# A change to a kernel

A Trainium2 kernel in raw Bass. Each change is traced through the code before it is run; then its result is given, and at the end why.

## The inputs

The reference program's inputs, by name, type and shape:

~~~text
dense_ctx: float32 [512, 16]
ids: int32 [512, 39]
tbl_0: float32 [1250, 16]
tbl_1: float32 [125000, 16]
tbl_2: float32 [1000, 16]
tbl_3: float32 [1000, 16]
tbl_4: float32 [1000, 16]
tbl_5: float32 [125000, 16]
tbl_6: float32 [1250, 16]
tbl_7: float32 [12500, 16]
tbl_8: float32 [125000, 16]
tbl_9: float32 [1250, 16]
tbl_10: float32 [1250, 16]
tbl_11: float32 [1000, 16]
tbl_12: float32 [1000, 16]
tbl_13: float32 [1000, 16]
tbl_14: float32 [1000, 16]
tbl_15: float32 [12500, 16]
tbl_16: float32 [1250, 16]
tbl_17: float32 [125000, 16]
tbl_18: float32 [12500, 16]
tbl_19: float32 [12500, 16]
tbl_20: float32 [12500, 16]
tbl_21: float32 [12500, 16]
tbl_22: float32 [1000, 16]
tbl_23: float32 [125000, 16]
tbl_24: float32 [125000, 16]
tbl_25: float32 [12500, 16]
tbl_26: float32 [12500, 16]
tbl_27: float32 [1000, 16]
tbl_28: float32 [1250, 16]
tbl_29: float32 [1250, 16]
tbl_30: float32 [12500, 16]
tbl_31: float32 [1250, 16]
tbl_32: float32 [1000, 16]
tbl_33: float32 [1250, 16]
tbl_34: float32 [1000, 16]
tbl_35: float32 [125000, 16]
tbl_36: float32 [1000, 16]
tbl_37: float32 [125000, 16]
tbl_38: float32 [1000, 16]
W_top1: float32 [400, 512]
b_top1: float32 [512]
W_top2: float32 [512, 256]
b_top2: float32 [256]
W_top3: float32 [256, 1]
L0_rec_f0: float32 [1521, 128]
L0_rec_f1: float32 [4992, 128]
L0_rec_f2: float32 [4992, 128]
~~~

## The kernel

This version passes the check below. Parts that the changes do not touch are left out, as marked.

~~~python
from contextlib import ExitStack
import numpy as np
import concourse.bass as bass
from concourse import mybir
from concourse.alu_op_type import AluOpType as ALU
F32 = mybir.dt.float32
F32R = mybir.dt.float32r
I32 = mybir.dt.int32
ACT = mybir.ActivationFunctionType
AX_X = mybir.AxisListType.X
FIELDS = 39
EMB = 16
BATCH = 512
MAPS = 128
P = 128
SAMPLES = P // EMB
TILES = 4
CHUNKS = 4
GROUPS = BATCH // P
GROUP_TILES = TILES * CHUNKS
CHUNK = TILES * P
CHUNK_SAMPLES = TILES * SAMPLES
SHIFTS = (FIELDS + 1) // 2
SHIFT0 = FIELDS - SHIFTS + 1
PAIRS = SHIFTS * FIELDS
CROSS = PAIRS - FIELDS
BLOCK_SHIFTS = P // FIELDS
BLOCK = BLOCK_SHIFTS * FIELDS
PAIR_BLOCKS = -(-SHIFTS // BLOCK_SHIFTS)
def block_shifts(k):
    return range(BLOCK_SHIFTS * k, min(BLOCK_SHIFTS * (k + 1), SHIFTS))
def block_rows(k):
    return len(block_shifts(k)) * FIELDS
BANK_FIELDS = 4
BANKS = -(-FIELDS // BANK_FIELDS)
RING = 5
ACT_BANKS = (0, 2, 3, 5, 6, 8, 9)
DVE_BANKS = (1, 4, 7)
assert sorted(ACT_BANKS + DVE_BANKS) == list(range(BANKS))
def bank_fields(j):
    return range(BANK_FIELDS * j, min(BANK_FIELDS * (j + 1), FIELDS))
ACT_SLOT = {f: n for n, f in enumerate(f for j in ACT_BANKS for f in bank_fields(j))}
DVE_ORDER = [f for j in DVE_BANKS for f in bank_fields(j)]
SLOTS = len(ACT_SLOT) + 2
POS_HIGH = {4 + 4 * k: k for k in range(PAIR_BLOCKS)}
POS_LOW = {6 + 4 * k: k for k in range(PAIR_BLOCKS)}
POS_CROSS1 = {10 + 4 * k: k for k in range(PAIR_BLOCKS)}
POS_C1_HIGH = 35
POS_C1_LOW = 37
POS_TILE_T = 5
POS_ROWS = 28
POS_FIELD_T = (30, 32, 34, 36)
POOL_PAIRS = ((0, 1, 2), (3, 4), (5, 6), ())
POOL_LOWS = ((0, 1), (2, 3), (4, 5), (6,))
POOL_LOW_CHUNKS = (0, 1)
POS_POOLED = 9
STEP_CROSS3 = 17
CROSS3_BANKS = (3, 4, 5, 6, 7, 8)
STEP_TOWER = 18
FIRST = 4
GATHER_STEPS = 7
MLP1 = 512
MLP2 = 256
DENSE = 16
K_MLP1 = 3
def at(group, per_group, const):
    return group * per_group + const
def cin_program(nc, ids, tables, dense_t, w0_a, w0_b, w1, w2, wt1, bt1, wt2, bt2, wt3, out):
    with ExitStack() as ctx:
        def sb(name, shape, dt=F32):
            return ctx.enter_context(nc.sbuf_tensor(name, shape, dt))
        def sem(name):
            return ctx.enter_context(nc.semaphore(name))
        prod = ctx.enter_context(nc.psum_tensor("prod", [P, RING, 512], F32))
        aux = ctx.enter_context(nc.psum_tensor("aux", [P, 512], F32))
        mid = ctx.enter_context(nc.psum_tensor("mid", [P, 512], F32))
        pool_ps = ctx.enter_context(nc.psum_tensor("pool_ps", [P, 512], F32))
        ids_sb = sb("ids_sb", [P, FIELDS], I32)
        rows = sb("rows", [P, 2 * FIELDS, EMB])
        x_field = sb("x_field", [2 * FIELDS, P * EMB])
        x_col = sb("x_col", [P, CHUNKS, TILES, FIELDS])
        pair_one = sb("pair_one", [BLOCK, CHUNK])
        pairs = sb("pairs", [BLOCK, PAIR_BLOCKS, CHUNK])
        pair_h = sb("pair_h", [BLOCK, PAIR_BLOCKS, CHUNK], F32R)
        pair_l = sb("pair_l", [BLOCK, PAIR_BLOCKS, CHUNK], F32R)
        w0_h = sb("w0_h", [BLOCK, PAIR_BLOCKS, MAPS], F32R)
        w0_l = sb("w0_l", [BLOCK, PAIR_BLOCKS, MAPS], F32R)
        w1_h = sb("w1_h", [P, FIELDS * MAPS], F32R)
        w1_l = sb("w1_l", [P, FIELDS * MAPS], F32R)
        w2_sb = sb("w2_sb", [P, FIELDS * MAPS])
        c1_h = sb("c1_h", [P, 2, CHUNK], F32R)
        c1_l = sb("c1_l", [P, 2, CHUNK], F32R)
        terms = sb("terms", [P, 2, SLOTS, MAPS])
# ... lines 94 to 113 left out
        w1_raw = pooled[:, :, :].rearrange("p f b -> p (f b)")[:, 0:FIELDS * MAPS]
        w0_a_raw = terms[:, 0, 0:PAIR_BLOCKS, :]
        w0_b_raw = terms[:, 0, PAIR_BLOCKS:2 * PAIR_BLOCKS, :]
        w0_sum = terms[:, 0, 2 * PAIR_BLOCKS:3 * PAIR_BLOCKS, :]
        ids_loaded = sem("ids_loaded")
        w0_loaded = sem("w0_loaded")
        w1_loaded = sem("w1_loaded")
# ... lines 121 to 124 left out
        consts_step = sem("consts_step")
        consts_ready = sem("consts_ready")
        w0_zeroed = sem("w0_zeroed")
        w0_summed = sem("w0_summed")
        w0_high = sem("w0_high")
        w0_ready = sem("w0_ready")
        w1_high = sem("w1_high")
        w1_ready = sem("w1_ready")
        field_t_ready = sem("field_t_ready")
        field_t_copied = sem("field_t_copied")
        tile_t_ready = sem("tile_t_ready")
        x_col_ready = sem("x_col_ready")
        one_loaded = sem("one_loaded")
        other_loaded = [sem(f"other_loaded_{k}") for k in range(PAIR_BLOCKS)]
        x_field_read = sem("x_field_read")
        first_pairs_ready = sem("first_pairs_ready")
        first_pairs_low = sem("first_pairs_low")
        pairs_ready = sem("pairs_ready")
        pair_high = sem("pair_high")
        pool_pair_low = sem("pool_pair_low")
        dve_pair_low = sem("dve_pair_low")
        cross1_ready = sem("cross1_ready")
        c1_high = sem("c1_high")
        c1_low = sem("c1_low")
# ... lines 149 to 167 left out
        def act_count(group, t, n):
            return at(group, len(ACT_BANKS) * GROUP_TILES, len(ACT_BANKS) * t + n)
        def dve_count(group, t, n):
            return at(group, len(DVE_ORDER) * GROUP_TILES, len(DVE_ORDER) * t + n)
        def tile_count(group, t, per_tile=1):
            return at(group, per_tile * GROUP_TILES, per_tile * t)
        def chunk_count(group, c, per_chunk=1):
            return at(group, per_chunk * CHUNKS, per_chunk * c)
        def is_first(group, c):
            return isinstance(group, int) and group == 0 and c == 0
        def wait_pairs(eng, group, c, k):
            if is_first(group, c):
                eng.wait_ge(first_pairs_ready, k + 1)
            else:
                eng.wait_ge(pairs_ready, chunk_count(group, c, PAIR_BLOCKS) + (k + 1 - PAIR_BLOCKS))
        def pool_makes_low(c):
            return c % CHUNKS in POOL_LOW_CHUNKS
        def wait_pair_low(eng, group, c, k):
            if is_first(group, c):
                eng.wait_ge(first_pairs_low, k + 1)
                return
            q, per_group = c % CHUNKS, len(POOL_LOW_CHUNKS) * PAIR_BLOCKS
            done = c // CHUNKS * per_group + k + 1
            if pool_makes_low(c):
                eng.wait_ge(pool_pair_low, at(group, per_group, done + POOL_LOW_CHUNKS.index(q) * PAIR_BLOCKS - PAIR_BLOCKS))
            else:
                eng.wait_ge(dve_pair_low, at(group, per_group, done + (q - len(POOL_LOW_CHUNKS)) * PAIR_BLOCKS))
        def make_pairs(ns, k, done):
            n = block_rows(k)
            ns.tensor_tensor(pairs[0:n, k, :], pairs[0:n, k, :], pair_one[0:n, :], ALU.mult).then_inc(done, 1)
        def make_pair_low(ns, k, done):
            n = block_rows(k)
            ns.tensor_tensor(pair_l[0:n, k, :], pairs[0:n, k, :], pair_h[0:n, k, :].bitcast(F32),
                             ALU.subtract).then_inc(done, 1)
        def run(step, eng, before):
            before()
            for t in range(FIRST):
                step(0, t)
            with eng.Fori(0, GROUPS - 1) as group:
                for t in range(FIRST, FIRST + GROUP_TILES):
                    step(group, t)
            for t in range(FIRST, GROUP_TILES):
                step(GROUPS - 1, t)
        def is_last(group):
            return isinstance(group, int) and group == GROUPS - 1
        def is_start(group, t):
            return isinstance(group, int) and group == 0 and t == 0
        block = ctx.enter_context(nc.Block())
        @block.sync
        def _(sp):
            sp.dma_start(ids_sb[:, :], ids[0:P, :]).then_inc(ids_loaded, 16)
            full, rest = (PAIR_BLOCKS - 1) * BLOCK, block_rows(PAIR_BLOCKS - 1)
            sp.dma_start(w0_a_raw[0:BLOCK, 0:PAIR_BLOCKS - 1, :],
                         w0_a[0:full, :].rearrange("(k p) m -> p k m", p=BLOCK)).then_inc(w0_loaded, 16)
            sp.dma_start(w0_a_raw[0:rest, PAIR_BLOCKS - 1, :], w0_a[full:PAIRS, :]).then_inc(w0_loaded, 16)
            sp.dma_start(w0_b_raw[0:BLOCK, 0:PAIR_BLOCKS - 1, :],
                         w0_b[0:full, :].rearrange("(k p) m -> p k m", p=BLOCK)).then_inc(w0_loaded, 16)
            sp.wait_ge(w0_zeroed, 1)
            sp.dma_start(w0_b_raw[0:CROSS - full, PAIR_BLOCKS - 1, :], w0_b[full:CROSS, :]).then_inc(w0_loaded, 16)
            sp.dma_start(w1_raw.rearrange("g (f m) -> g f m", m=MAPS),
                         w1.rearrange("(f g) m -> g f m", g=MAPS)).then_inc(w1_loaded, 16)
            sp.dma_start(w2_sb[:, :].rearrange("g (f m) -> g f m", m=MAPS),
                         w2.rearrange("(f g) m -> g f m", g=MAPS)).then_inc(w2_loaded, 16)
            sp.dma_start(wt1_sb[:, :, :], wt1[0:K_MLP1 * P, :].rearrange("(k p) m -> p k m", p=P)).then_inc(tower_loaded, 16)
            sp.dma_start(wt1_d[:, :], wt1[K_MLP1 * P:, :]).then_inc(tower_loaded, 16)
            sp.dma_start(wt2_sb[:, :, :], wt2.rearrange("(k p) m -> p k m", p=P)).then_inc(tower_loaded, 16)
            sp.dma_start(wt3_sb[:, :], wt3).then_inc(tower_loaded, 16)
            sp.dma_start(bt1_sb[:, :], bt1).then_inc(tower_loaded, 16)
            sp.dma_start(bt2_sb[:, :], bt2).then_inc(tower_loaded, 16)
            sp.dma_start(dense_sb[:, :], dense_t).then_inc(tower_loaded, 16)
            def spread_fields(group, c):
                cols = slice((c % CHUNKS) * CHUNK, (c % CHUNKS + 1) * CHUNK)
                if not is_first(group, c):
                    wait_pairs(sp, group, c - 1, PAIR_BLOCKS - 1)
                if c % CHUNKS == 0:
                    sp.wait_ge(field_t_copied, at(group, len(POS_FIELD_T), (c // CHUNKS + 1) * len(POS_FIELD_T)))
                for r in range(BLOCK_SHIFTS):
                    sp.dma_start(pair_one[r * FIELDS:(r + 1) * FIELDS, :],
                                 x_field[0:FIELDS, cols]).then_inc(one_loaded, 16)
                for k in range(PAIR_BLOCKS):
                    if not is_first(group, c):
                        wait_pair_low(sp, group, c - 1, k)
                    for r, t in enumerate(block_shifts(k)):
                        sp.dma_start(pairs[r * FIELDS:(r + 1) * FIELDS, k, :],
                                     x_field[SHIFT0 + t:SHIFT0 + t + FIELDS, cols]).then_inc(other_loaded[k], 16)
            def wait_spread(group, c):
                sp.wait_ge(one_loaded, chunk_count(group, c + 1, 16 * BLOCK_SHIFTS))
                for k in range(PAIR_BLOCKS):
                    sp.wait_ge(other_loaded[k], chunk_count(group, c + 1, 16 * len(block_shifts(k))))
            spread_fields(0, 0)
            spread_fields(0, 1)
            with sp.Fori(0, GROUPS - 1) as group:
                sp.wait_ge(rows_loaded, at(group, 16 * FIELDS, 16 * FIELDS))
                sp.dma_start(ids_sb[:, :], ids[bass.ds(group * P + P, P), :]).then_inc(ids_loaded, 16)
                for c in range(2, CHUNKS):
                    spread_fields(group, c)
                wait_spread(group, CHUNKS - 1)
                sp.sem_inc(x_field_read, 1)
                for c in range(CHUNKS, CHUNKS + 2):
                    spread_fields(group, c)
            for c in range(2, CHUNKS):
                spread_fields(GROUPS - 1, c)
            sp.wait_ge(y_saved, GROUPS)
            sp.dma_start(out, y_sb[:, :]).then_inc(y_stored, 16)
            sp.wait_ge(y_stored, 16)
        @block.gpsimd
        def _(pool):
            def gather(fields):
                for f in fields:
                    nc.gpsimd.indirect_dma_start(
                        rows[:, f, :], None, tables[f],
                        bass.IndirectOffsetOnAxis(ap=ids_sb[:, f:f + 1], axis=0)).then_inc(rows_loaded, 16)
            def products(group, c, k):
                if k == 0:
                    pool.wait_ge(one_loaded, chunk_count(group, c + 1, 16 * BLOCK_SHIFTS))
                pool.wait_ge(other_loaded[k], chunk_count(group, c + 1, 16 * len(block_shifts(k))))
                make_pairs(nc.gpsimd, k, pairs_ready)
            def lows(group, c, k):
                wait_pairs(pool, group, c, k)
                pool.wait_ge(pair_high, chunk_count(group, c, PAIR_BLOCKS) + (k + 1))
                if k == 0:
                    pool.wait_ge(cross1_ready, chunk_count(group, c))
                make_pair_low(nc.gpsimd, k, pool_pair_low)
            def before():
                nc.gpsimd.memset(ident[:, :], 0.0).then_inc(consts_step, 1)
                nc.gpsimd.memset(own[:, :], 1.0).then_inc(consts_step, 1)
                pool.wait_ge(consts_step, 2)
                nc.gpsimd.affine_select(out=ident[:, :], in_=ident[:, :], compare_op=ALU.not_equal, fill=1.0,
                                        base=0, pattern=[[-1, P]], channel_multiplier=1)
                nc.gpsimd.affine_select(out=own[:, :], in_=own[:, :], compare_op=ALU.is_ge, fill=0.0,
                                        base=0, pattern=[[-EMB, SAMPLES]], channel_multiplier=1).then_inc(consts_step, 1)
                pool.wait_ge(consts_step, 3)
                nc.gpsimd.affine_select(out=own[:, :], in_=own[:, :], compare_op=ALU.is_ge, fill=0.0,
                                        base=EMB - 1, pattern=[[EMB, SAMPLES]], channel_multiplier=-1).then_inc(consts_step, 1)
                pool.wait_ge(consts_step, 4)
                nc.gpsimd.tensor_copy(x_diag[:, :, :, FIELDS],
                                      own[:, :].unsqueeze(1).broadcast_to([P, 2, SAMPLES])).then_inc(consts_ready, 1)
                pool.wait_ge(ids_loaded, 16)
                gather(range(FIELDS))
            per_step = -(-FIELDS // GATHER_STEPS)
            def step(group, t):
                c, i = t // TILES, t % TILES
                gathers = FIRST <= t < FIRST + GATHER_STEPS and not is_last(group)
                if gathers and t == FIRST:
                    pool.wait_ge(ids_loaded, at(group, 16, 32))
                    pool.wait_ge(field_t_ready, at(group, len(POS_FIELD_T), len(POS_FIELD_T)))
                pool.wait_ge(x_col_ready, chunk_count(group, c + 1))
                if not (isinstance(group, int) and group == 0 and t < 2):
                    pool.wait_ge(pool_ready, tile_count(group, t - 1))
                nc.gpsimd.tensor_tensor(
                    x_diag[:, t % 2, :, 0:FIELDS],
                    x_col[:, c % CHUNKS, i, 0:FIELDS].unsqueeze(1).broadcast_to([P, SAMPLES, FIELDS]),
                    own[:, :].unsqueeze(2).broadcast_to([P, SAMPLES, FIELDS]), ALU.mult).then_inc(x_diag_ready, 1)
                if not (is_last(group) and c + 1 >= CHUNKS):
                    for k in POOL_PAIRS[i]:
                        products(group, c + 1, k)
                    for k in POOL_LOWS[i] if pool_makes_low(c + 1) else ():
                        lows(group, c + 1, k)
                if gathers:
                    gather(range(FIELDS)[(t - FIRST) * per_step:(t - FIRST + 1) * per_step])
            run(step, pool, before)
        @block.tensor
        def _(pe):
            def field_transposes(group, g, bank):
                pe.wait_ge(consts_ready, 1)
                if g == 0:
                    pe.wait_ge(rows_doubled, at(group, 1, 1))
                    if not (isinstance(group, int) and group == 0):
                        pe.wait_ge(x_col_ready, chunk_count(group, 0))
                elif bank is aux:
                    pe.wait_ge(field_t_copied, at(group, len(POS_FIELD_T), g))
                for d in range(4):
                    mm = pe.matmul(bank[0:2 * FIELDS, d * P:(d + 1) * P], rows[:, :, 4 * g + d], ident[:, :],
                                   start=True, stop=True)
                mm.then_inc(field_t_ready, 1)
            def tile_transposes(group, c):
                pe.wait_ge(consts_ready, 1)
                if c % CHUNKS == 0:
                    pe.wait_ge(field_t_copied, at(group, len(POS_FIELD_T), (c // CHUNKS + 1) * len(POS_FIELD_T)))
                if not is_first(group, c):
                    pe.wait_ge(x_col_ready, chunk_count(group, c))
                for i in range(TILES):
                    cols = (c % CHUNKS * TILES + i) * P
                    mm = pe.matmul(aux[:, i * FIELDS:(i + 1) * FIELDS], x_field[0:FIELDS, cols:cols + P],
                                   ident[0:FIELDS, 0:FIELDS], start=True, stop=True)
                mm.then_inc(tile_t_ready, 1)
            def cross1(group, c, k):
                if k == 0:
                    if is_first(group, c):
                        pe.wait_ge(w0_ready, 1)
                    else:
                        pe.wait_ge(out1_saved, chunk_count(group, c))
                wait_pair_low(pe, group, c, k)
                n = block_rows(k)
                for a, b in ((w0_h, pair_h), (w0_l, pair_h), (w0_h, pair_l)):
                    mm = pe.matmul(mid[:, :], a[0:n, k, :], b[0:n, k, :],
                                   start=(k == 0 and a is w0_h and b is pair_h),
                                   stop=(k == PAIR_BLOCKS - 1 and b is pair_l))
                if k == PAIR_BLOCKS - 1:
                    mm.then_inc(cross1_ready, 1)
            def pool_columns(group, t):
                pe.wait_ge(c2_ready, tile_count(group, t + 1, 2))
                pe.wait_ge(x_diag_ready, tile_count(group, t + 1))
                if not is_start(group, t):
                    pe.wait_ge(pooled_saved, tile_count(group, t))
                n = SAMPLES * (FIELDS + 1)
                pe.matmul(pool_ps[:, 0:n], c2[:, t % 2, :],
                          x_diag[:, t % 2, :, :].rearrange("p b f -> p (b f)"),
                          start=True, stop=True).then_inc(pool_ready, 1)
            def cross3(group, fields):
                if fields[0] == 0:
                    pe.wait_ge(pooled_saved, tile_count(group, GROUP_TILES))
                    pe.wait_ge(w2_loaded, 16)
                for f in fields:
                    mm = pe.matmul(aux[:, 0:P], w2_sb[:, f * MAPS:(f + 1) * MAPS], pooled[:, f, :],
                                   start=(f == 0), stop=(f == FIELDS - 1))
                if fields[-1] == FIELDS - 1:
                    mm.then_inc(cross3_ready, 1)
            def tower1(group, j):
                if j == 0:
                    pe.wait_ge(out3_ready, at(group, 1, 1))
                    pe.wait_ge(out1_ready, at(group, 1, 1))
                    pe.wait_ge(out2_ready, at(group, 1, 1))
                    pe.wait_ge(tower_loaded, 16 * 7)
                cols = slice(j * P, (j + 1) * P)
# ... lines 393 to 396 left out
                if j == MLP1 // P - 1:
                    mm.then_inc(h1_ready, 1)
            def tower2(group):
                pe.wait_ge(h1_saved, at(group, 1, 1))
                for j in range(MLP2 // P):
                    cols = slice(j * P, (j + 1) * P)
                    for k in range(MLP1 // P):
                        mm = pe.matmul(aux[:, cols], wt2_sb[:, k, cols], h1[:, k, :],
                                       start=(k == 0), stop=(k == MLP1 // P - 1))
                mm.then_inc(h2_ready, 1)
            def tower3(group):
                pe.wait_ge(h2_saved, at(group, 1, 1))
                for k in range(MLP2 // P):
                    mm = pe.matmul(aux[0:1, 0:P], wt3_sb[:, k:k + 1], h2[:, k, :],
                                   start=(k == 0), stop=(k == MLP2 // P - 1))
                mm.then_inc(y_ready, 1)
            def before():
                for g in range(4):
                    field_transposes(0, g, prod[:, g, :])
                tile_transposes(0, 0)
                for k in range(PAIR_BLOCKS):
                    cross1(0, 0, k)
            cross3_step = -(-FIELDS // len(CROSS3_BANKS))
            def step(group, t):
                c, i = t // TILES, t % TILES
                for j in range(BANKS):
                    n = BANKS * t + j
                    if i == 0 and j == 0:
                        pe.wait_ge(c1_low, chunk_count(group, c + 1))
                        if is_start(group, t):
                            pe.wait_ge(w1_ready, 1)
                    if not (isinstance(group, int) and group == 0 and n < RING):
                        tb, jb = (n - RING) // BANKS, (n - RING) % BANKS
                        if jb in ACT_BANKS:
                            pe.wait_ge(act_bank_done, act_count(group, tb, ACT_BANKS.index(jb) + 1))
                        else:
                            pe.wait_ge(dve_unit_done, dve_count(group, tb, BANK_FIELDS * (DVE_BANKS.index(jb) + 1)))
                    fs = bank_fields(j)
                    cols = slice(fs[0] * MAPS, (fs[-1] + 1) * MAPS)
                    bank = prod[:, n % RING, 0:len(fs) * MAPS]
                    high = c1_h[:, c % 2, i * P:(i + 1) * P]
                    low = c1_l[:, c % 2, i * P:(i + 1) * P]
                    pe.matmul(bank, high, w1_h[:, cols], start=True, stop=False)
                    pe.matmul(bank, high, w1_l[:, cols], start=False, stop=False)
                    pe.matmul(bank, low, w1_h[:, cols], start=False, stop=True).then_inc(prod_ready, 1)
                    pos = BANKS * i + j
                    next_chunk = not (is_last(group) and c + 1 >= CHUNKS)
                    if next_chunk:
                        if pos in POS_CROSS1:
                            cross1(group, c + 1, POS_CROSS1[pos])
                        if pos == POS_TILE_T:
                            tile_transposes(group, c + 1)
                    if c % CHUNKS == 2 and pos in POS_FIELD_T and not is_last(group):
                        field_transposes(group + 1, POS_FIELD_T.index(pos), aux)
                    if j == POS_POOLED and not is_start(group, t):
                        pool_columns(group, t - 1)
                    if t == STEP_CROSS3 and j in CROSS3_BANKS:
                        n = CROSS3_BANKS.index(j) * cross3_step
                        cross3(group, range(FIELDS)[n:n + cross3_step])
                    if t == STEP_TOWER and 1 <= j <= MLP1 // P:
                        tower1(group, j - 1)
                    if t == STEP_TOWER and j == 8:
                        tower2(group)
                    if t == STEP_TOWER + 1 and j == 3:
                        tower3(group)
# ... lines 462 to 470 left out
        def _(act):
            def double_rows(group):
                act.wait_ge(rows_loaded, at(group, 16 * FIELDS, 16 * FIELDS))
                nc.scalar.activation(rows[:, FIELDS:2 * FIELDS, :], rows[:, 0:FIELDS, :],
                                     ACT.Copy).then_inc(rows_doubled, 1)
            def copy_fields(group, g, bank):
                if g == 0 and not (isinstance(group, int) and group == 0):
                    act.wait_ge(x_field_read, at(group, 1, 0))
                act.wait_ge(field_t_ready, at(group, 4, g + 1))
                nc.scalar.activation(
                    x_field[:, :].rearrange("f (b d) -> f d b", d=EMB)[:, 4 * g:4 * g + 4, :],
                    bank[0:2 * FIELDS, :].rearrange("f (d b) -> f d b", b=P), ACT.Copy).then_inc(field_t_copied, 1)
            def copy_columns(group, c):
                act.wait_ge(tile_t_ready, chunk_count(group, c + 1))
                nc.scalar.activation(x_col[:, c % CHUNKS, :, :],
                                     aux[:, 0:TILES * FIELDS].rearrange("p (i f) -> p i f", f=FIELDS),
                                     ACT.Copy).then_inc(x_col_ready, 1)
            def pair_highs(group, c, k):
                wait_pairs(act, group, c, k)
                if k == 0 and not is_first(group, c):
                    act.wait_ge(cross1_ready, chunk_count(group, c))
                n = block_rows(k)
                nc.scalar.activation(pair_h[0:n, k, :], pairs[0:n, k, :], ACT.Copy).then_inc(pair_high, 1)
            def c1_highs(group, c):
                act.wait_ge(cross1_ready, chunk_count(group, c + 1))
                nc.scalar.activation(c1_h[:, c % 2, :], mid[:, :], ACT.Copy).then_inc(c1_high, 1)
            def save_pooled(group, t):
                act.wait_ge(pool_ready, tile_count(group, t + 1))
                b = SAMPLES * (t % GROUP_TILES)
                nc.scalar.activation(
                    pooled[:, :, b:b + SAMPLES],
                    pool_ps[:, 0:SAMPLES * (FIELDS + 1)].rearrange("g (b f) -> g f b", b=SAMPLES),
                    ACT.Copy).then_inc(pooled_saved, 1)
            def save_out2(group):
                act.wait_ge(pooled_saved, tile_count(group, GROUP_TILES))
                nc.scalar.activation(out2[:, :], pooled[:, FIELDS, :], ACT.Copy).then_inc(out2_ready, 1)
            def before():
                act.wait_ge(consts_ready, 1)
                nc.scalar.activation(warm[:, :], ident[:, 0:1], ACT.Copy)
                double_rows(0)
                for g in range(4):
                    copy_fields(0, g, prod[:, g, :])
                copy_columns(0, 0)
                for k in range(PAIR_BLOCKS):
                    pair_highs(0, 0, k)
                c1_highs(0, 0)
                act.wait_ge(w0_ready, 1)
            def step(group, t):
                c, i = t // TILES, t % TILES
                for j in range(BANKS):
                    if j in ACT_BANKS:
                        if i == 0 and j == 0:
                            act.wait_ge(x_col_ready, chunk_count(group, c + 1))
                        if j == 0 and not (isinstance(group, int) and group == 0 and t < 2):
                            act.wait_ge(c2_ready, tile_count(group, t - 1, 2))
                        act.wait_ge(prod_ready, tile_count(group, t, BANKS) + (j + 1))
                        for f in bank_fields(j):
                            b = f % BANK_FIELDS
                            a = nc.scalar.activation(
                                terms[:, t % 2, ACT_SLOT[f], :],
                                prod[:, (BANKS * t + j) % RING, b * MAPS:(b + 1) * MAPS], ACT.Copy,
                                scale=x_col[:, c % CHUNKS, i, f:f + 1])
                        a.then_inc(act_bank_done, 1)
                    pos = BANKS * i + j
                    if not (is_last(group) and c + 1 >= CHUNKS):
                        if pos in POS_HIGH:
                            pair_highs(group, c + 1, POS_HIGH[pos])
                        if pos == POS_C1_HIGH:
                            c1_highs(group, c + 1)
                        if pos - 2 == POS_TILE_T:
                            copy_columns(group, c + 1)
                    if c % CHUNKS == 2 and pos == POS_ROWS and not is_last(group):
                        double_rows(group + 1)
                    if c % CHUNKS == 2 and pos - 1 in POS_FIELD_T and not is_last(group):
                        copy_fields(group + 1, POS_FIELD_T.index(pos - 1), aux)
                    if j == 1 and not (isinstance(group, int) and group == 0 and t < 2):
                        save_pooled(group, t - 2)
                    if t == GROUP_TILES + 1 and j == 2:
                        save_out2(group)
# ... lines 550 to 552 left out
            save_out2(GROUPS - 1)
        @block.vector
        def _(dve):
            def pair_lows(group, c, k):
                first = is_first(group, c)
                wait_pairs(dve, group, c, k)
                dve.wait_ge(pair_high, chunk_count(group, c, PAIR_BLOCKS) + (k + 1))
                if k == 0 and not first:
                    dve.wait_ge(cross1_ready, chunk_count(group, c))
                make_pair_low(nc.vector, k, first_pairs_low if first else dve_pair_low)
            def c1_lows(group, c):
                dve.wait_ge(c1_high, chunk_count(group, c + 1))
                nc.vector.tensor_tensor(c1_l[:, c % 2, :], mid[:, :], c1_h[:, c % 2, :].bitcast(F32),
                                        ALU.subtract).then_inc(c1_low, 1)
                q = c % CHUNKS
                if q == 0 and c > 0:
                    keep_out1(group)
                    dve.wait_ge(out1_ready, at(group, 1, 1))
                nc.vector.tensor_reduce(out1[:, q * CHUNK_SAMPLES:(q + 1) * CHUNK_SAMPLES],
                                        mid[:, :].rearrange("m (b d) -> m b d", d=EMB), AX_X,
                                        ALU.add).then_inc(out1_saved, 1)
            def keep_out1(group):
                dve.wait_ge(out1_saved, chunk_count(group, CHUNKS))
                nc.vector.tensor_copy(out1_done[:, :], out1[:, :]).then_inc(out1_ready, 1)
            def sum_terms(group, t, half):
                dve.wait_ge(act_bank_done, act_count(group, t + 1, 0))
                dve.wait_ge(dve_unit_done, dve_count(group, t + 1, 0))
                if not (isinstance(group, int) and group == 0 and t < 2):
                    dve.wait_ge(pool_ready, tile_count(group, t - 1))
                cols = slice(half * MAPS // 2, (half + 1) * MAPS // 2)
                nc.vector.tensor_reduce(c2[:, t % 2, cols],
                                        terms[:, t % 2, :, cols].rearrange("p s m -> p m s"), AX_X,
                                        ALU.add).then_inc(c2_ready, 1)
            def save_out3(group):
                dve.wait_ge(cross3_ready, at(group, 1, 1))
                nc.vector.tensor_copy(out3[:, :], aux[:, 0:P]).then_inc(out3_ready, 1)
            def relu(ready, saved, dst, bias, n, group):
                dve.wait_ge(ready, at(group, 1, 1))
                for j in range(n):
                    v = nc.vector.tensor_scalar(dst[:, j, :], aux[:, j * P:(j + 1) * P], bias[:, j:j + 1], 0.0,
                                                ALU.add, ALU.max)
                v.then_inc(saved, 1)
            def save_y(group):
                dve.wait_ge(y_ready, at(group, 1, 1))
                nc.vector.tensor_scalar(y_sb[:, bass.ds(group * P, P)], aux[0:1, 0:P], 1.0, None,
                                        ALU.mult).then_inc(y_saved, 1)
            def before():
                nc.vector.memset(w0_b_raw[:, PAIR_BLOCKS - 1, :], 0.0).then_inc(w0_zeroed, 1)
                full = PAIR_BLOCKS - 1
                dve.wait_ge(w0_zeroed, 1)
                dve.wait_ge(w0_loaded, 16 * 4)
                parts = ((slice(0, BLOCK), slice(0, full)),
                         (slice(0, block_rows(full)), slice(full, PAIR_BLOCKS)))
                for r, k in parts:
                    nc.vector.tensor_tensor(w0_sum[r, k, :], w0_a_raw[r, k, :], w0_b_raw[r, k, :],
                                            ALU.add).then_inc(w0_summed, 1)
                dve.wait_ge(w0_summed, 2)
                for r, k in parts:
                    nc.vector.tensor_copy(w0_h[r, k, :], w0_sum[r, k, :]).then_inc(w0_high, 1)
                dve.wait_ge(w0_high, 2)
                for r, k in parts:
                    v = nc.vector.tensor_tensor(w0_l[r, k, :], w0_sum[r, k, :], w0_h[r, k, :].bitcast(F32),
                                                ALU.subtract)
                v.then_inc(w0_ready, 1)
                dve.wait_ge(w1_loaded, 16)
                nc.vector.tensor_copy(w1_h[:, :], w1_raw).then_inc(w1_high, 1)
                dve.wait_ge(w1_high, 1)
                nc.vector.tensor_tensor(w1_l[:, :], w1_raw, w1_h[:, :].bitcast(F32),
                                        ALU.subtract).then_inc(w1_ready, 1)
                dve.wait_ge(one_loaded, 16 * BLOCK_SHIFTS)
                for k in range(PAIR_BLOCKS + 1):
                    if k < PAIR_BLOCKS:
                        dve.wait_ge(other_loaded[k], 16 * len(block_shifts(k)))
                        make_pairs(nc.vector, k, first_pairs_ready)
                    if k > 0:
                        pair_lows(0, 0, k - 1)
                c1_lows(0, 0)
            def step(group, t):
                c, i = t // TILES, t % TILES
                for j in range(BANKS):
                    if j in DVE_BANKS:
                        if j == DVE_BANKS[0]:
                            dve.wait_ge(x_col_ready, chunk_count(group, c + 1))
                        dve.wait_ge(prod_ready, tile_count(group, t, BANKS) + (j + 1))
                        for f in bank_fields(j):
                            b, n = f % BANK_FIELDS, DVE_ORDER.index(f)
                            src = prod[:, (BANKS * t + j) % RING, b * MAPS:(b + 1) * MAPS]
                            x = x_col[:, c % CHUNKS, i, f:f + 1]
                            acc = terms[:, t % 2, SLOTS - 2 + n % 2, :]
                            if n < 2:
                                v = nc.vector.tensor_scalar(acc, src, x, None, ALU.mult)
                            else:
                                dve.wait_ge(dve_unit_done, dve_count(group, t, n - 1))
                                v = nc.vector.scalar_tensor_tensor(out=acc, in0=src, scalar=x, in1=acc,
                                                                   op0=ALU.mult, op1=ALU.add)
                            v.then_inc(dve_unit_done, 1)
                    if j == 1 and not is_start(group, t):
                        sum_terms(group, t - 1, 0)
                    if j == 5 and not is_start(group, t):
                        sum_terms(group, t - 1, 1)
                    pos = BANKS * i + j
                    if not (is_last(group) and c + 1 >= CHUNKS):
                        if pos in POS_LOW and not pool_makes_low(c + 1):
                            pair_lows(group, c + 1, POS_LOW[pos])
                        if pos == POS_C1_LOW:
                            c1_lows(group, c + 1)
                    if t == STEP_CROSS3 and j == 9:
                        save_out3(group)
                    if t == STEP_TOWER and j == 6:
                        relu(h1_ready, h1_saved, h1, bt1_sb, MLP1 // P, group)
                    if t == STEP_TOWER + 1 and j == 0:
                        relu(h2_ready, h2_saved, h2, bt2_sb, MLP2 // P, group)
                    if t == STEP_TOWER + 1 and j == 5:
                        save_y(group)
# ... lines 667 to 675 left out
def kernel(**inputs):
    import concourse.bacc as bacc
    from concourse.bass_utils import run_bass_kernel_spmd
    f = np.tile(np.arange(FIELDS), SHIFTS)
# ... lines 680 to 698 left out
    ap = {n: nc.dram_tensor(n, a.shape, mybir.dt.from_np(a.dtype), kind="ExternalInput").ap()
          for n, a in arrays.items()}
    out = nc.dram_tensor("y", (1, BATCH), F32, kind="ExternalOutput").ap()
# ... lines 702 to 706 left out
~~~

## The check

Each version is built for the chip and then run in the instruction-level simulator with its race detector on. The run must end, and the outputs must be finite and agree with the reference within bounds. A version can fail by a data race, a semaphore race, a deadlock, NaN or inf, wrong values, a read of memory that it has not written, or a refusal by the build. The simulator fills memory that was never written with NaN and refuses most reads of bytes that still belong to an earlier tile.

## Change 1, to the kernel above

~~~diff
--- before.py
+++ after.py
@@ -42,17 +42,13 @@
 ACT_SLOT = {f: n for n, f in enumerate(f for j in ACT_BANKS for f in bank_fields(j))}
 DVE_ORDER = [f for j in DVE_BANKS for f in bank_fields(j)]
 SLOTS = len(ACT_SLOT) + 2
-POS_HIGH = {4 + 4 * k: k for k in range(PAIR_BLOCKS)}
-POS_LOW = {6 + 4 * k: k for k in range(PAIR_BLOCKS)}
 POS_CROSS1 = {10 + 4 * k: k for k in range(PAIR_BLOCKS)}
 POS_C1_HIGH = 35
 POS_C1_LOW = 37
 POS_TILE_T = 5
 POS_ROWS = 28
 POS_FIELD_T = (30, 32, 34, 36)
-POOL_PAIRS = ((0, 1, 2), (3, 4), (5, 6), ())
-POOL_LOWS = ((0, 1), (2, 3), (4, 5), (6,))
-POOL_LOW_CHUNKS = (0, 1)
+POOL_PAIRS = ((0, 1), (2, 3), (4, 5), (6,))
 POS_POOLED = 9
 STEP_CROSS3 = 17
 CROSS3_BANKS = (3, 4, 5, 6, 7, 8)
@@ -79,12 +75,9 @@
         rows = sb("rows", [P, 2 * FIELDS, EMB])
         x_field = sb("x_field", [2 * FIELDS, P * EMB])
         x_col = sb("x_col", [P, CHUNKS, TILES, FIELDS])
-        pair_one = sb("pair_one", [BLOCK, CHUNK])
-        pairs = sb("pairs", [BLOCK, PAIR_BLOCKS, CHUNK])
-        pair_h = sb("pair_h", [BLOCK, PAIR_BLOCKS, CHUNK], F32R)
-        pair_l = sb("pair_l", [BLOCK, PAIR_BLOCKS, CHUNK], F32R)
-        w0_h = sb("w0_h", [BLOCK, PAIR_BLOCKS, MAPS], F32R)
-        w0_l = sb("w0_l", [BLOCK, PAIR_BLOCKS, MAPS], F32R)
+        pair_one = sb("pair_one", [BLOCK, 2, CHUNK])
+        pairs = sb("pairs", [BLOCK, 2, PAIR_BLOCKS, CHUNK])
+        w0_sum = sb("w0_sum", [BLOCK, PAIR_BLOCKS, MAPS])
         w1_h = sb("w1_h", [P, FIELDS * MAPS], F32R)
         w1_l = sb("w1_l", [P, FIELDS * MAPS], F32R)
         w2_sb = sb("w2_sb", [P, FIELDS * MAPS])
@@ -114,7 +107,6 @@
         w1_raw = pooled[:, :, :].rearrange("p f b -> p (f b)")[:, 0:FIELDS * MAPS]
         w0_a_raw = terms[:, 0, 0:PAIR_BLOCKS, :]
         w0_b_raw = terms[:, 0, PAIR_BLOCKS:2 * PAIR_BLOCKS, :]
-        w0_sum = terms[:, 0, 2 * PAIR_BLOCKS:3 * PAIR_BLOCKS, :]
         ids_loaded = sem("ids_loaded")
         w0_loaded = sem("w0_loaded")
         w1_loaded = sem("w1_loaded")
@@ -125,8 +117,6 @@
         consts_step = sem("consts_step")
         consts_ready = sem("consts_ready")
         w0_zeroed = sem("w0_zeroed")
-        w0_summed = sem("w0_summed")
-        w0_high = sem("w0_high")
         w0_ready = sem("w0_ready")
         w1_high = sem("w1_high")
         w1_ready = sem("w1_ready")
@@ -138,11 +128,7 @@
         other_loaded = [sem(f"other_loaded_{k}") for k in range(PAIR_BLOCKS)]
         x_field_read = sem("x_field_read")
         first_pairs_ready = sem("first_pairs_ready")
-        first_pairs_low = sem("first_pairs_low")
         pairs_ready = sem("pairs_ready")
-        pair_high = sem("pair_high")
-        pool_pair_low = sem("pool_pair_low")
-        dve_pair_low = sem("dve_pair_low")
         cross1_ready = sem("cross1_ready")
         c1_high = sem("c1_high")
         c1_low = sem("c1_low")
@@ -180,25 +166,10 @@
                 eng.wait_ge(first_pairs_ready, k + 1)
             else:
                 eng.wait_ge(pairs_ready, chunk_count(group, c, PAIR_BLOCKS) + (k + 1 - PAIR_BLOCKS))
-        def pool_makes_low(c):
-            return c % CHUNKS in POOL_LOW_CHUNKS
-        def wait_pair_low(eng, group, c, k):
-            if is_first(group, c):
-                eng.wait_ge(first_pairs_low, k + 1)
-                return
-            q, per_group = c % CHUNKS, len(POOL_LOW_CHUNKS) * PAIR_BLOCKS
-            done = c // CHUNKS * per_group + k + 1
-            if pool_makes_low(c):
-                eng.wait_ge(pool_pair_low, at(group, per_group, done + POOL_LOW_CHUNKS.index(q) * PAIR_BLOCKS - PAIR_BLOCKS))
-            else:
-                eng.wait_ge(dve_pair_low, at(group, per_group, done + (q - len(POOL_LOW_CHUNKS)) * PAIR_BLOCKS))
-        def make_pairs(ns, k, done):
+        def make_pairs(ns, c, k, done):
             n = block_rows(k)
-            ns.tensor_tensor(pairs[0:n, k, :], pairs[0:n, k, :], pair_one[0:n, :], ALU.mult).then_inc(done, 1)
-        def make_pair_low(ns, k, done):
-            n = block_rows(k)
-            ns.tensor_tensor(pair_l[0:n, k, :], pairs[0:n, k, :], pair_h[0:n, k, :].bitcast(F32),
-                             ALU.subtract).then_inc(done, 1)
+            ns.tensor_tensor(pairs[0:n, c % 2, k, :], pairs[0:n, c % 2, k, :], pair_one[0:n, c % 2, :],
+                             ALU.mult).then_inc(done, 1)
         def run(step, eng, before):
             before()
             for t in range(FIRST):
@@ -237,18 +208,16 @@
             sp.dma_start(dense_sb[:, :], dense_t).then_inc(tower_loaded, 16)
             def spread_fields(group, c):
                 cols = slice((c % CHUNKS) * CHUNK, (c % CHUNKS + 1) * CHUNK)
-                if not is_first(group, c):
-                    wait_pairs(sp, group, c - 1, PAIR_BLOCKS - 1)
+                if not (isinstance(group, int) and group == 0 and c < 2):
+                    sp.wait_ge(cross1_ready, chunk_count(group, c - 1))
                 if c % CHUNKS == 0:
                     sp.wait_ge(field_t_copied, at(group, len(POS_FIELD_T), (c // CHUNKS + 1) * len(POS_FIELD_T)))
                 for r in range(BLOCK_SHIFTS):
-                    sp.dma_start(pair_one[r * FIELDS:(r + 1) * FIELDS, :],
+                    sp.dma_start(pair_one[r * FIELDS:(r + 1) * FIELDS, c % 2, :],
                                  x_field[0:FIELDS, cols]).then_inc(one_loaded, 16)
                 for k in range(PAIR_BLOCKS):
-                    if not is_first(group, c):
-                        wait_pair_low(sp, group, c - 1, k)
                     for r, t in enumerate(block_shifts(k)):
-                        sp.dma_start(pairs[r * FIELDS:(r + 1) * FIELDS, k, :],
+                        sp.dma_start(pairs[r * FIELDS:(r + 1) * FIELDS, c % 2, k, :],
                                      x_field[SHIFT0 + t:SHIFT0 + t + FIELDS, cols]).then_inc(other_loaded[k], 16)
             def wait_spread(group, c):
                 sp.wait_ge(one_loaded, chunk_count(group, c + 1, 16 * BLOCK_SHIFTS))
@@ -281,13 +250,7 @@
                 if k == 0:
                     pool.wait_ge(one_loaded, chunk_count(group, c + 1, 16 * BLOCK_SHIFTS))
                 pool.wait_ge(other_loaded[k], chunk_count(group, c + 1, 16 * len(block_shifts(k))))
-                make_pairs(nc.gpsimd, k, pairs_ready)
-            def lows(group, c, k):
-                wait_pairs(pool, group, c, k)
-                pool.wait_ge(pair_high, chunk_count(group, c, PAIR_BLOCKS) + (k + 1))
-                if k == 0:
-                    pool.wait_ge(cross1_ready, chunk_count(group, c))
-                make_pair_low(nc.gpsimd, k, pool_pair_low)
+                make_pairs(nc.gpsimd, c, k, pairs_ready)
             def before():
                 nc.gpsimd.memset(ident[:, :], 0.0).then_inc(consts_step, 1)
                 nc.gpsimd.memset(own[:, :], 1.0).then_inc(consts_step, 1)
@@ -321,8 +284,6 @@
                 if not (is_last(group) and c + 1 >= CHUNKS):
                     for k in POOL_PAIRS[i]:
                         products(group, c + 1, k)
-                    for k in POOL_LOWS[i] if pool_makes_low(c + 1) else ():
-                        lows(group, c + 1, k)
                 if gathers:
                     gather(range(FIELDS)[(t - FIRST) * per_step:(t - FIRST + 1) * per_step])
             run(step, pool, before)
@@ -357,12 +318,10 @@
                         pe.wait_ge(w0_ready, 1)
                     else:
                         pe.wait_ge(out1_saved, chunk_count(group, c))
-                wait_pair_low(pe, group, c, k)
+                wait_pairs(pe, group, c, k)
                 n = block_rows(k)
-                for a, b in ((w0_h, pair_h), (w0_l, pair_h), (w0_h, pair_l)):
-                    mm = pe.matmul(mid[:, :], a[0:n, k, :], b[0:n, k, :],
-                                   start=(k == 0 and a is w0_h and b is pair_h),
-                                   stop=(k == PAIR_BLOCKS - 1 and b is pair_l))
+                mm = pe.matmul(mid[:, :], w0_sum[0:n, k, :], pairs[0:n, c % 2, k, :],
+                               start=(k == 0), stop=(k == PAIR_BLOCKS - 1))
                 if k == PAIR_BLOCKS - 1:
                     mm.then_inc(cross1_ready, 1)
             def pool_columns(group, t):
@@ -485,12 +444,6 @@
                 nc.scalar.activation(x_col[:, c % CHUNKS, :, :],
                                      aux[:, 0:TILES * FIELDS].rearrange("p (i f) -> p i f", f=FIELDS),
                                      ACT.Copy).then_inc(x_col_ready, 1)
-            def pair_highs(group, c, k):
-                wait_pairs(act, group, c, k)
-                if k == 0 and not is_first(group, c):
-                    act.wait_ge(cross1_ready, chunk_count(group, c))
-                n = block_rows(k)
-                nc.scalar.activation(pair_h[0:n, k, :], pairs[0:n, k, :], ACT.Copy).then_inc(pair_high, 1)
             def c1_highs(group, c):
                 act.wait_ge(cross1_ready, chunk_count(group, c + 1))
                 nc.scalar.activation(c1_h[:, c % 2, :], mid[:, :], ACT.Copy).then_inc(c1_high, 1)
@@ -511,8 +464,6 @@
                 for g in range(4):
                     copy_fields(0, g, prod[:, g, :])
                 copy_columns(0, 0)
-                for k in range(PAIR_BLOCKS):
-                    pair_highs(0, 0, k)
                 c1_highs(0, 0)
                 act.wait_ge(w0_ready, 1)
             def step(group, t):
@@ -533,8 +484,6 @@
                         a.then_inc(act_bank_done, 1)
                     pos = BANKS * i + j
                     if not (is_last(group) and c + 1 >= CHUNKS):
-                        if pos in POS_HIGH:
-                            pair_highs(group, c + 1, POS_HIGH[pos])
                         if pos == POS_C1_HIGH:
                             c1_highs(group, c + 1)
                         if pos - 2 == POS_TILE_T:
@@ -553,13 +502,6 @@
             save_out2(GROUPS - 1)
         @block.vector
         def _(dve):
-            def pair_lows(group, c, k):
-                first = is_first(group, c)
-                wait_pairs(dve, group, c, k)
-                dve.wait_ge(pair_high, chunk_count(group, c, PAIR_BLOCKS) + (k + 1))
-                if k == 0 and not first:
-                    dve.wait_ge(cross1_ready, chunk_count(group, c))
-                make_pair_low(nc.vector, k, first_pairs_low if first else dve_pair_low)
             def c1_lows(group, c):
                 dve.wait_ge(c1_high, chunk_count(group, c + 1))
                 nc.vector.tensor_tensor(c1_l[:, c % 2, :], mid[:, :], c1_h[:, c % 2, :].bitcast(F32),
@@ -604,15 +546,7 @@
                 parts = ((slice(0, BLOCK), slice(0, full)),
                          (slice(0, block_rows(full)), slice(full, PAIR_BLOCKS)))
                 for r, k in parts:
-                    nc.vector.tensor_tensor(w0_sum[r, k, :], w0_a_raw[r, k, :], w0_b_raw[r, k, :],
-                                            ALU.add).then_inc(w0_summed, 1)
-                dve.wait_ge(w0_summed, 2)
-                for r, k in parts:
-                    nc.vector.tensor_copy(w0_h[r, k, :], w0_sum[r, k, :]).then_inc(w0_high, 1)
-                dve.wait_ge(w0_high, 2)
-                for r, k in parts:
-                    v = nc.vector.tensor_tensor(w0_l[r, k, :], w0_sum[r, k, :], w0_h[r, k, :].bitcast(F32),
-                                                ALU.subtract)
+                    v = nc.vector.tensor_tensor(w0_sum[r, k, :], w0_a_raw[r, k, :], w0_b_raw[r, k, :], ALU.add)
                 v.then_inc(w0_ready, 1)
                 dve.wait_ge(w1_loaded, 16)
                 nc.vector.tensor_copy(w1_h[:, :], w1_raw).then_inc(w1_high, 1)
@@ -620,12 +554,9 @@
                 nc.vector.tensor_tensor(w1_l[:, :], w1_raw, w1_h[:, :].bitcast(F32),
                                         ALU.subtract).then_inc(w1_ready, 1)
                 dve.wait_ge(one_loaded, 16 * BLOCK_SHIFTS)
-                for k in range(PAIR_BLOCKS + 1):
-                    if k < PAIR_BLOCKS:
-                        dve.wait_ge(other_loaded[k], 16 * len(block_shifts(k)))
-                        make_pairs(nc.vector, k, first_pairs_ready)
-                    if k > 0:
-                        pair_lows(0, 0, k - 1)
+                for k in range(PAIR_BLOCKS):
+                    dve.wait_ge(other_loaded[k], 16 * len(block_shifts(k)))
+                    make_pairs(nc.vector, 0, k, first_pairs_ready)
                 c1_lows(0, 0)
             def step(group, t):
                 c, i = t // TILES, t % TILES
@@ -652,8 +583,6 @@
                         sum_terms(group, t - 1, 1)
                     pos = BANKS * i + j
                     if not (is_last(group) and c + 1 >= CHUNKS):
-                        if pos in POS_LOW and not pool_makes_low(c + 1):
-                            pair_lows(group, c + 1, POS_LOW[pos])
                         if pos == POS_C1_LOW:
                             c1_lows(group, c + 1)
                     if t == STEP_CROSS3 and j == 9:
~~~

### Trace

**Step 1. The hunks, in order.**
- Constants: `POS_HIGH`, `POS_LOW`, `POOL_LOWS` and `POOL_LOW_CHUNKS` go. `POOL_PAIRS` becomes `((0, 1), (2, 3), (4, 5), (6,))`.
- Buffers: `pair_one` and `pairs` get a leading index of 2. `pair_h`, `pair_l`, `w0_h` and `w0_l` go, and `w0_sum` becomes a buffer of its own instead of a view of `terms`.
- Semaphores: `w0_summed`, `w0_high`, `first_pairs_low`, `pair_high`, `pool_pair_low` and `dve_pair_low` go.
- Helpers: `wait_pair_low` and `make_pair_low` go; `make_pairs` takes `c` and indexes `c % 2`.
- Sync: `spread_fields` waits on `cross1_ready` at `chunk_count(group, c - 1)`, and only outside group 0 chunks 0 and 1. The waits on `wait_pairs` and `wait_pair_low` go.
- Pool: `lows` goes.
- Tensor: `cross1` does one F32 matmul per block.
- Scalar: `pair_highs` goes.
- Vector: `pair_lows` goes, the w0 preparation shrinks to one add per part, and the first chunk makes products only.

**Step 2. Space and names.** SHIFTS = 20, BLOCK_SHIFTS = 3, BLOCK = 117, PAIR_BLOCKS = 7. Per partition, `pairs` grows by 14336 bytes, `pair_one` by 2048 and `w0_sum` by 3584. The removed F32R pair buffers free 28672 and the removed w0 buffers 7168, so the total falls. No printed line still uses a removed name. Closed.

**Step 3. Is the new matmul legal, and is each operand written?** `pe.matmul(mid[:, :], w0_sum[0:n, k, :], pairs[0:n, c % 2, k, :], ...)` has both operands F32 in SBUF, as `cross3` does with `w2_sb` and `pooled`. The output is 512 fp32 columns, one bank. For k = 6, `block_shifts(6)` is 18, 19, so n = 78, and the second part of the w0 add writes rows 0 to 77 of k = 6. For k = 0..5, n = 117, and the first part writes 117 rows. `start` holds at k = 0 and `stop` at k = 6: one group in `mid`. `w0_ready` rides on the second add, and the tensor engine waits for it at the first `cross1`. Vector is a strict FIFO, and the two adds touch disjoint columns. Operands and coverage hold.

**Step 4. Do the raw w0 views in `terms` survive long enough?** `w0_a_raw` takes slots 0..6 and `w0_b_raw` slots 7..13 of `terms[:, 0]`. Scalar waits `w0_ready` at the end of `before()`, ahead of its first write of `terms`. Vector's own writes come in `step`, and need `prod_ready`, which follows `cross1` and so `w0_ready`. Closed by those waits.

**Step 5. Is a half of `pairs` refilled while it is still read?** The refill for c waits `cross1_ready` at `chunk_count(group, c - 1)`. For group 0, c = 2 that is 1: `cross1` of chunk 0 is complete. For c = 3 it is 2, and for c = 5 it is 4, so chunk 3 is complete. The half c % 2 was last read by chunk c-2. `cross1` waited for all seven products of c-2, so `pair_one[:, c % 2]` is free too. In the next group, c = 2 waits 4 * group + 1, the same rule. The reuse of bytes is ordered.

**Step 6. Is there a new cycle?** Pool at step t waits `pool_ready` for tiles through t-2, which the tensor engine issues at step t-1, j = 9. Block 6 is now made at i = 3, and the tensor engine needs it at position 34, in that same tile at j = 4; its `x_diag` for the tile is wanted only one step later. Sync's spread of chunk 5 needs `cross1` of chunk 3, issued during chunk 2's steps, and spread 4 needs `field_t_copied`, also from chunk 2. No wait points back at itself.

**Step 7. What ordered the load semaphores, and what orders them now?** `one_loaded` is one semaphore for all chunks, as is each `other_loaded[k]`. Before, sync held chunk c behind `wait_pairs(sp, group, c - 1, PAIR_BLOCKS - 1)` before its first `pair_one` DMA. The last product of c-1 had itself waited for c-1's loads, so those counts were complete before any increment of chunk c could be issued. Per-block waits `wait_pair_low` did the same for `pairs`. Both are removed.

Now the start runs `spread_fields(0, 0)` and then `spread_fields(0, 1)`. For c = 0 the only wait is `field_t_copied` at 4. For c = 1, `if not (isinstance(group, int) and group == 0 and c < 2)` skips the new wait, and `c % CHUNKS == 0` is false. Sync therefore issues chunk 1's three `pair_one` DMAs directly behind chunk 0's 3 + 20 DMAs, with no wait at all.

**Step 8. Can the reader's wait be met by the wrong increments?** Vector does `dve.wait_ge(one_loaded, 16 * BLOCK_SHIFTS)`, which is 48. Chunk 0 supplies 3 * 16 = 48, and chunk 1 supplies another 48 on the same semaphore. Both sets may be in flight, up to 96 in all. `dve.wait_ge(other_loaded[k], 48)` for k = 0..5 and 32 for k = 6 have the same doubled supply. The Trainium skill's DMA page says that completion is not FIFO per issuing engine, and that two in-flight DMAs sharing a semaphore let an early wait pass on the later DMA's engine completions. A wait for 48 can then be met partly by chunk 1, with a row block of `pair_one[:, 0]` still landing. Issue order on the sync queue does not close this, since it is not completion order.

**Step 9. Does it recur in steady state?** Sync issues chunk 3 once `cross1_ready` reaches 2, that is chunks 0 and 1 consumed. Chunk 2's loads may still be in flight then, and Pool's `products(0, 2, 0)` waits `one_loaded` at 3 * 48 = 144 while chunk 3 can raise it towards 192. The new wait speaks of c-2 and nothing waits for c-1's loads. The same fault repeats for every chunk.

`wait_spread(group, CHUNKS - 1)` is sound: at that point nothing beyond chunk 3 has been issued, so its total is the full supply.

**Step 10. Remaining places.** `c1_highs` and `c1_lows` still go through `cross1_ready` and `c1_high`. `mid` is overwritten only after `out1_saved`. Sync's x_field reads are still covered by `x_field_read`. The partly omitted tower and kernel lines do not enter into this.

**Step 11. Weighing.** The arithmetic, space, reuse and progress hold. The fault is that double buffering doubled the data slots but kept one load semaphore per stream. It exists at the very first chunk on every schedule, since no wait lies between the two initial spreads. It would show as a semaphore wait that different increments can meet; the possible early read of `pair_one` or `pairs` is its data-side consequence and ranks second. The forecast is a semaphore race on `one_loaded` or `other_loaded[k]`.

Verdict before the run: it fails with a semaphore race (chance of passing: 6 in 100).

### Result

The version failed with a semaphore race.

~~~text
SemaphoreRace: SP (I-91) increments semaphore 117:one_loaded from 48 to 64 and is not ordered after DVE (I-4686)'s wait for it >= 48, which can be met by SP (I-68) (incremented it to 16), SP (I-69) (incremented it to 32), SP (I-70) (incremented it to 48) and also by SP (I-69) (incremented it to 32), SP (I-70) (incremented it to 48) and this update: on hardware the wait may pass after either.
~~~

## Trying a fix

Steps 7 and 8 found this: SP's I-68 to I-70 are chunk 0's three `pair_one` DMAs (16 to 48), I-91 is chunk 1's first (48 to 64), and DVE's I-4686 waits for 48. Each half needs its own `one_loaded` and `other_loaded[k]`, at every reader, Pool and `wait_spread` included.

~~~diff
--- before.py
+++ after.py
@@ -125,6 +125,6 @@
         tile_t_ready = sem("tile_t_ready")
         x_col_ready = sem("x_col_ready")
-        one_loaded = sem("one_loaded")
-        other_loaded = [sem(f"other_loaded_{k}") for k in range(PAIR_BLOCKS)]
+        one_loaded = [sem(f"one_loaded_{h}") for h in range(2)]
+        other_loaded = [[sem(f"other_loaded_{h}_{k}") for k in range(PAIR_BLOCKS)] for h in range(2)]
         x_field_read = sem("x_field_read")
         first_pairs_ready = sem("first_pairs_ready")
@@ -160,4 +160,6 @@
         def chunk_count(group, c, per_chunk=1):
             return at(group, per_chunk * CHUNKS, per_chunk * c)
+        def half_count(group, c, per_chunk):
+            return at(group, per_chunk * (CHUNKS // 2), per_chunk * (c // 2 + 1))
         def is_first(group, c):
             return isinstance(group, int) and group == 0 and c == 0
@@ -215,13 +217,14 @@
                 for r in range(BLOCK_SHIFTS):
                     sp.dma_start(pair_one[r * FIELDS:(r + 1) * FIELDS, c % 2, :],
-                                 x_field[0:FIELDS, cols]).then_inc(one_loaded, 16)
+                                 x_field[0:FIELDS, cols]).then_inc(one_loaded[c % 2], 16)
                 for k in range(PAIR_BLOCKS):
                     for r, t in enumerate(block_shifts(k)):
                         sp.dma_start(pairs[r * FIELDS:(r + 1) * FIELDS, c % 2, k, :],
-                                     x_field[SHIFT0 + t:SHIFT0 + t + FIELDS, cols]).then_inc(other_loaded[k], 16)
+                                     x_field[SHIFT0 + t:SHIFT0 + t + FIELDS, cols]).then_inc(other_loaded[c % 2][k], 16)
             def wait_spread(group, c):
-                sp.wait_ge(one_loaded, chunk_count(group, c + 1, 16 * BLOCK_SHIFTS))
-                for k in range(PAIR_BLOCKS):
-                    sp.wait_ge(other_loaded[k], chunk_count(group, c + 1, 16 * len(block_shifts(k))))
+                for b in (c - 1, c):
+                    sp.wait_ge(one_loaded[b % 2], half_count(group, b, 16 * BLOCK_SHIFTS))
+                    for k in range(PAIR_BLOCKS):
+                        sp.wait_ge(other_loaded[b % 2][k], half_count(group, b, 16 * len(block_shifts(k))))
             spread_fields(0, 0)
             spread_fields(0, 1)
@@ -249,6 +252,6 @@
             def products(group, c, k):
                 if k == 0:
-                    pool.wait_ge(one_loaded, chunk_count(group, c + 1, 16 * BLOCK_SHIFTS))
-                pool.wait_ge(other_loaded[k], chunk_count(group, c + 1, 16 * len(block_shifts(k))))
+                    pool.wait_ge(one_loaded[c % 2], half_count(group, c, 16 * BLOCK_SHIFTS))
+                pool.wait_ge(other_loaded[c % 2][k], half_count(group, c, 16 * len(block_shifts(k))))
                 make_pairs(nc.gpsimd, c, k, pairs_ready)
             def before():
@@ -554,7 +557,7 @@
                 nc.vector.tensor_tensor(w1_l[:, :], w1_raw, w1_h[:, :].bitcast(F32),
                                         ALU.subtract).then_inc(w1_ready, 1)
-                dve.wait_ge(one_loaded, 16 * BLOCK_SHIFTS)
+                dve.wait_ge(one_loaded[0], 16 * BLOCK_SHIFTS)
                 for k in range(PAIR_BLOCKS):
-                    dve.wait_ge(other_loaded[k], 16 * len(block_shifts(k)))
+                    dve.wait_ge(other_loaded[0][k], 16 * len(block_shifts(k)))
                     make_pairs(nc.vector, 0, k, first_pairs_ready)
                 c1_lows(0, 0)
~~~

Chunk c+2 is the next to raise chunk c's semaphores, and SP issues it only after `cross1_ready` for c, behind every product's load wait. CHUNKS is even, so parity holds across groups; `half_count` adds two chunks per group, and chunk 4 correctly needs three. `wait_spread` covers both halves. Eight more semaphores are the space risk, with six removed by the change. A fault hidden behind the first remains possible, but the retraced buffer reuse is ordered, so passing is likely. Chance of passing: 88 in 100.

The patched version passed the check.

The pass, in the simulator and not on a chip, bears out the shared counts as the fault. The patch cures it and adds no more order than needed: `spread_fields(0, 1)` still follows `spread_fields(0, 0)` without a wait, so the double buffering is kept. No overlap is given up; the price is eight semaphores. No run tested the hunks in `products` and `wait_spread` alone, and no other printed place needs the same mend.

## Why change 1 failed

For a wait for at least a count of DMA increments, an increment that it did not count is safe only when it is ordered after the wait or after the increments that the wait counted. Queue order gives neither for two sets of DMAs. Before the change, `wait_pairs` and `wait_pair_low` for c - 1 gave the first.

A chip can be harmed: the DMA page of the Trainium skill reports stale reads on trn2 from two in-flight DMAs sharing a semaphore.

The trace in hindsight. Steps 7 and 8 decided it, and both hold: no wait between the two first spreads, and 48 wanted against a supply of 96.

Step 9 is false in "The same fault repeats for every chunk" and "nothing waits for c-1's loads". Chunk 3 of a looped group is excepted: `wait_spread(group, CHUNKS - 1)` holds sync until its loads are complete, before chunk 4 is issued, and in the last group nothing follows chunk 3. Chunks 0, 1 and 2 remain exposed.

The failing run showed only the first chunk's race. The later ones rest on the code: the patched version mended all of them at once, so its pass does not show them singly.

To carry over. When a load gets more than one buffer, check that each increment by a later chunk's DMA, on a semaphore that an earlier chunk's wait uses, is ordered after that wait or after the increments that the wait counts; waits that freed the old single buffer may also have been what separated the counts.
